# A change to a kernel

A Trainium2 kernel in raw Bass. Each change is traced through the code before it is run; then its result is given, and at the end why.

## The inputs

From the reference program:

~~~python
kernel_name = 'mk_adj_preln_d4_adj_r2_c7b0a1'
~~~

The reference program's inputs, by name, type and shape:

~~~text
x: float32 [8, 1024, 128]
adj: int32 [8, 1024, 1024]
L0_gnn_Wq: float32 [128, 128]
L0_gnn_bq: float32 [128]
L0_gnn_Wk: float32 [128, 128]
L0_gnn_bk: float32 [128]
L0_gnn_Wv: float32 [128, 128]
L0_gnn_bv: float32 [128]
L0_gnn_Wo: float32 [128, 128]
L0_gnn_bo: float32 [128]
L0_gnn_gamma: float32 [128]
L0_gnn_beta: float32 [128]
L1_gnn_weight: float32 [3, 128, 128]
L1_gnn_w_ih: float32 [384, 128]
L1_gnn_w_hh: float32 [384, 128]
L1_gnn_b_ih: float32 [384]
L1_gnn_b_hh: float32 [384]
L2_gnn_W: float32 [256, 128]
L2_gnn_b: float32 [128]
L3_gnn_w_rel1: float32 [2, 128, 128]
L3_gnn_w_root1: float32 [128, 128]
L3_gnn_b1: float32 [128]
L3_gnn_w_rel2: float32 [2, 128, 128]
L3_gnn_w_root2: float32 [128, 128]
L3_gnn_b2: float32 [128]
~~~

## The kernel

This version passes the check below. Parts that the changes do not touch are left out, as marked.

~~~python
import concourse.bass as bass
from concourse import mybir
from contextlib import ExitStack
P = 128
BATCH, NODES, DIM = 8, 1024, 128
TILES = NODES // P
HEADS = 4
HEAD = DIM // HEADS
HALF = 512
HALVES = NODES // HALF
PER_HALF = HALF // P
LAYERS = 3
# ... lines 13 to 16 left out
SLOTS = 25
FIXED = 6
BIG = 2.0 ** 100
EPS = 1e-5
F8_ONE = 0x38
FIRST_SLOTS = 39
RINGS = {"a": 4, "b": 3}
# ... lines 24 to 36 stand in the diff
            order.append(("a_mask", step // HEADS + 2))
        if step == 2:
            order.append(("a_beta",))
    rest = slots(FIRST_SLOTS, TILES * FIXED)
    cuts = [round(i * len(rest) / 9) for i in range(10)]
    rest = [rest[a:b] for a, b in zip(cuts, cuts[1:])]
    order += [("a_rinv",)] + rest[0] + [("a_outdeg", t) for t in range(4)] + [("a_y",)] + rest[1]
# ... lines 44 to 59 stand in the diff
    both = {"a_turnh": "ahT" + rest, "a_q": "q", "a_k": "k", "a_v": "v", "a_rinv": "rinvT", "a_y": "y",
            "b_turnh": "hT" + rest, "b_pool": "pool", "b_degrec": "degrec"}
    if name in both:
        return [f"{both[name]}_{j}" for j in range(HALVES)]
    if name in ("a_gather", "b_cgather"):
        u = "u" if name == "a_gather" else "cu"
        return [f"{u}{stage[1]}_{j}" for j in range(HALVES)] if stage[2] == 0 else []
    if name in ("a_natural", "b_cnatural"):
        return [("nat" if name == "a_natural" else "cnat") + rest]
    if name == "a_gates":
# ... lines 70 to 75 stand in the diff
        return [f"slot{rest}_{j}" for j in range(HALVES)]
    if name == "b_rank":
        return [f"rank_{rest}_{j}" for j in range(HALVES)]
    if name == "b_conv":
        return ["cy" + rest]
    return []
def turn_table(order):
    table = {}
    for stream in RINGS:
        names = [n for stage in order if stage[0].startswith(stream) for n in turns_of(stage)]
        table.update((name, (stream, i)) for i, name in enumerate(names))
    return table
def program(nc, A, out):
    f32, f16, bf16 = mybir.dt.float32, mybir.dt.float16, mybir.dt.bfloat16
# ... lines 90 to 93 left out
    AX = mybir.AxisListType
    ctx = ExitStack()
    with ctx:
        def sb(name, shape, dt):
            return ctx.enter_context(nc.sbuf_tensor(name, shape, dt))
        def sem(name):
            s = ctx.enter_context(nc.semaphore(name))
            sems.append(s)
            return s
# ... lines 103 to 109 stand in the diff
        whh = sb("whh", [P, GATES * DIM], f32)
        wmsgT = sb("wmsgT", [P, LAYERS, DIM], f32)
        wgate = sb("wgate", [P, LAYERS, GATES * DIM], f32)
        wpool = sb("wpool", [P, 2, DIM], f32)
        wroot = sb("wroot", [P, CONVS, DIM], f32)
        wrel = sb("wrel", [P, CONVS, DIM], f32)
        cols = sb("cols", [P, 10], f32)
        BQ, BK, BIH, BHH, BCONV = 0, 1, 2, 5, 8
# ... lines 118 to 121 left out
        ones_row = sb("ones_row", [P, NODES], f16)
        slotnum = sb("slotnum", [P, SLOTS + 1], f32)
        raw = sb("raw", [P, 2, NODES], i32)
        edge = sb("edge", [P, TILES, NODES], f16)
# ... lines 126 to 150 left out
        all_parts = probT[:, RING - 2:RING, :, :].rearrange("p a t n -> p (a t n)").bitcast(f16)\
            .rearrange("p (a n) -> p a n", a=4)
        parts = [[all_parts[:, 2 * i + a, :] for a in range(2)] for i in range(2)]
# ... lines 154 to 157 left out
        rwide = sb("rwide", [P, TILES, HEADS, HEAD], f32)
        qk32 = [attU, rwide[:, :, :, :].rearrange("p a b c -> p (a b c)")]
        uT = sb("uT", [P, NODES], f32)
        auT = attU
        gates = stack[:, :, :, :].rearrange("p a b c -> p (a b c)").bitcast(f32)\
            .rearrange("p (g n) -> p g n", g=8)
        R, X, Z, N = range(4)
# ... lines 165 to 171 stand in the diff
        extra_i = sb("extra_i", [1, TILES], i32)
        more_i = sb("more_i", [1, 1], i32)
        first_i = sb("first_i", [1, TILES], i32)
        outdeg = sb("outdeg", [P, TILES], f32)
# ... lines 176 to 183 left out
        S = AB[:, 0:2, :].rearrange("p a b -> p (a b)")
        PT = AB[:, 2:4, :]
        O = ctx.enter_context(nc.psum_tensor("O", [P, HALF], f32))
        G = ctx.enter_context(nc.psum_tensor("G", [P, RINGS["b"], HALF], f32))
        const_loaded = sem("const_loaded")
        ident_set = sem("ident_set")
# ... lines 190 to 203 left out
        ah_ready = sem("ah_ready")
        ynorm_ready, beta_added, ax_ready = sem("ynorm_ready"), sem("beta_added"), sem("ax_ready")
        ahead1_ready = sem("ahead1_ready")
        h_ready = sem("h_ready")
# ... lines 208 to 215 stand in the diff
        probT_ready = [sem(f"probT_ready{i}") for i in range(2)]
        summed, sum_kept = sem("summed"), sem("sum_kept")
        rwide_ready = sem("rwide_ready")
# ... lines 219 to 226 stand in the diff
        pooled = [sem(f"pooled{i}") for i in range(HALVES)]
        picked = [sem(f"picked{i}") for i in range(HALVES)]
        degwide_ready = sem("degwide_ready")
        pool_done = sem("pool_done")
# ... lines 231 to 233 left out
        with nc.Block() as block:
            LOADS = [(wq, A["wqT"]), (wk, A["wkT"]), (wv, A["wvT"]), (wo, A["woT"]), (wih, A["wihT"]),
                     (whh, A["whhT"]), (wmsgT, A["wmsgT"]), (wpool, A["wpool"]), (wroot, A["wroot"]),
                     (wrel, A["wrel"]), (cols, A["cols"]), (rows, A["rows"])]
            @block.sync
            def _(sp):
                for dst, src in LOADS:
                    sp.dma_start(dst[tuple([slice(None)] * len(dst.shape))], src).then_inc(const_loaded, 16)
            @block.gpsimd
# ... lines 243 to 259 stand in the diff
                pe.wait_ge(const_loaded, 16 * len(LOADS))
                for layer in range(LAYERS):
                    nc.tensor.matmul(G[:, layer, 0:GATES * DIM], wmsgT[:, layer, :], wih[:, :],
                                     start=True, stop=True).then_inc(wgate_made, 1)
            @block.vector
            def _(dve):
                dve.wait_ge(const_loaded, 16 * len(LOADS))
                nc.vector.tensor_scalar(cols[:, BQ:BQ + 1], cols[:, BQ:BQ + 1], HEAD ** -0.5, None, op0=ALU.mult)
                nc.vector.tensor_tensor(half_b[:, 0:2], cols[:, BIH:BIH + 2], cols[:, BHH:BHH + 2],
                                        op=ALU.add).then_inc(dve_small, 1)
                dve.wait_ge(dve_small, 1)
                nc.vector.tensor_scalar(half_b[:, 0:2], half_b[:, 0:2], 0.5, None, op0=ALU.mult)
                nc.vector.tensor_scalar(half_b[:, 2:3], cols[:, BHH + 2:BHH + 3], 0.5, None, op0=ALU.mult)
# ... lines 273 to 276 left out
        def stages(block, following, ahead, graph):
# ... lines 278 to 281 left out
            def halves(j):
                return slice(j * HALF, (j + 1) * HALF), slice(j * PER_HALF, (j + 1) * PER_HALF)
# ... lines 284 to 289 left out
            def wait_filled(eng, name):
                bank, before, full, _ = place_of(name)
                eng.wait_ge(full, before + 1)
                return bank
            def wait_drained(eng, *names):
                for name in names:
                    _, before, _, empty = place_of(name)
                    eng.wait_ge(empty, before + 1)
            def is_drained(ins, name):
                ins.then_inc(place_of(name)[3], 1)
            def used_before(stage, w, bank):
                names = [n for s in ORDER[:ORDER.index(stage)] if s[0].startswith(w) for n in turns_of(s)]
                return sum(1 for i in range(len(names)) if i % RINGS[w] == bank)
            @block.sync
            def _(sp):
                if graph is not None:
                    sp.dma_start(edge1[:, :, :], ahead1[:, :, :]).then_inc(edge1_ready, 16)
                if ahead is not None:
                    sp.dma_start(ax[:, :, :], A["x"][bass.ds(ahead, 1), :, :]
                                 .rearrange("o (t p) c -> p (o t) c", p=P)).then_inc(x_loaded, 16)
                    def load_tile(t):
                        if t >= 2:
                            sp.wait_ge(ahead1_ready, t - 1)
                            sp.wait_ge(barred_ready, t - 1)
                        sp.dma_start(raw[:, t % 2, :], A["adj"][bass.ds(ahead, 1), t * P:(t + 1) * P, :]
# ... lines 315 to 321 stand in the diff
                                         all_parts[HEAD * hd:HEAD * (hd + 1), q_part:2 + k_part + 1:2 + k_part - q_part, :])\
                                .then_inc(stacked[hd], 16)
                    for t in range(2, TILES):
                        load_tile(t)
                if following is not None:
                    if ahead is not None:
                        wait_filled(sp, f"ahT1_{HALVES - 1}")
                        sp.wait_ge(alow_ready, HALVES)
                    sp.dma_start(ah[:, :, :], A["x"][bass.ds(following, 1), :, :]
                                 .rearrange("o (t p) c -> p (o t) c", p=P)).then_inc(next_loaded, 16)
                if graph is not None:
                    wait_drained(sp, *(f"cnat{CONVS - 1}_{j}" for j in range(HALVES)))
                    sp.dma_start(out[bass.ds(graph, 1), :, :].rearrange("o (t p) c -> p (o t) c", p=P),
                                 h[:, :, :]).then_inc(stored, 16)
                    sp.wait_ge(stored, 16)
            @block.gpsimd
            def _(pool):
                def rstd_of(w, n):
                    pool.wait_ge(meanvar_ready[w], TILES * (n + 1))
                    nc.gpsimd.tensor_scalar(rstd[w][:, :], meanvar[w][:, :, 1], EPS, None,
                                            op0=ALU.add).then_inc(var_ready[w], 1)
# ... lines 343 to 345 left out
                def masks_ahead(t):
# ... lines 347 to 349 left out
                    nc.gpsimd.tensor_scalar(barred[:, t, :], raw[:, t % 2, :], 0.0, -BIG,
                                            op0=ALU.is_equal, op1=ALU.mult).then_inc(barred_ready, 1)
                    nc.gpsimd.tensor_scalar(ahead1[:, t, :], raw[:, t % 2, :], 1.0, F8_ONE,
                                            op0=ALU.is_equal, op1=ALU.mult).then_inc(ahead1_ready, 1)
                for stage in ORDER:
                    if stage[0] == "a_mask":
                        masks_ahead(stage[1])
                    elif stage == ("a_beta",):
                        pool.wait_ge(x_loaded, 16)
                        nc.gpsimd.tensor_tensor(ax[:, :, :], ax[:, :, :],
                                                rows[:, BETA:BETA + 1, :].to_broadcast([P, TILES, DIM]),
                                                op=ALU.add).then_inc(beta_added, 1)
                    elif stage[0] == "b_stats":
                        rstd_of(1, stage[1])
                    elif stage[0] == "a_stats":
                        rstd_of(0, stage[1])
                    elif stage[0] == "c_stats":
                        rstd_of(2, 0)
                    elif stage == ("a_maxdeg",):
# ... lines 369 to 376 stand in the diff
            def _(act):
                def affine(w, n, j, dst, src, func, done):
                    act.wait_ge(shift_ready[w], n + 1)
                    for t in range(j * PER_HALF, (j + 1) * PER_HALF):
                        nc.scalar.activation(dst[:, t, :], src[:, t, :], func, scale=rstd[w][:, t:t + 1],
                                             bias=shift[w][:, t:t + 1]).then_inc(done, 1)
                def high_part(dst, src, j, src_ready, count, done):
                    act.wait_ge(src_ready, count)
                    nc.scalar.activation(dst[:, halves(j)[1], :], src[:, halves(j)[1], :], ACT.Copy).then_inc(done, 1)
                def to_T(name, dst):
                    for j in range(HALVES):
                        bank = wait_filled(act, f"{name}_{j}")
                        is_drained(nc.scalar.activation(dst[:, halves(j)[0]], bank, ACT.Copy), f"{name}_{j}")
                def a_affine(j):
                    affine(0, 1, j, ah, ax, ACT.Relu, ah_ready)
# ... lines 392 to 398 stand in the diff
                    if s < STEPS:
                        act.wait_ge(masked_ready, s + 1)
                        if s >= 2:
                            act.wait_ge(turned[1], s - 1)
                        nc.scalar.activation(prob[:, s % 2, :], masked[:, s % 2, :], ACT.Exp, scale=-1.0,
                                             bias=negmax[:, s:s + 1], accum_out=rowsum[:, s:s + 1])\
                            .then_inc(probs_ready, 1)
                    if 1 <= s <= STEPS:
                        for j in range(2):
# ... lines 408 to 413 left out
                            nc.scalar.activation(probT[:, (s - 1) % RING, j * PER_HALF:(j + 1) * PER_HALF, :],
                                                 in_tiles(PT[:, j, :]), ACT.Copy).then_inc(probT_ready[j], 1)
                def a_outdeg(t):
# ... lines 417 to 419 left out
                    nc.scalar.activation(ignored[:, :], edge[:, t, :], ACT.Copy,
                                         accum_out=outdeg[:, t:t + 1]).then_inc(outdeg_ready, 1)
                def b_affine(n, j):
                    affine(1, n, j, h, x, ACT.Relu, h_ready)
                    high_part(high, h, j, h_ready, TILES * n + PER_HALF * (j + 1), high_ready)
                def a_gather(layer, k):
                    for j in range(HALVES) if k else ():
                        name = f"u{layer}_{j}"
                        is_drained(nc.scalar.activation(auT[:, halves(j)[0]], wait_filled(act, name), ACT.Copy), name)
                def a_gates(layer, j):
                    g = 4 * j
                    for name, place, func, b_ in (("r", R, ACT.Tanh, 0), ("hn", X, ACT.Identity, 2),
                                                  ("z", Z, ACT.Tanh, 1)):
                        bank = wait_filled(act, f"{name}{layer}_{j}")
                        is_drained(nc.scalar.activation(gates[:, g + place, :], bank, func, scale=0.5,
                                                        bias=half_b[:, b_:b_ + 1]), f"{name}{layer}_{j}")
                    wait_drained(act, f"in{layer}_{j}")
                    nc.scalar.activation(gates[:, g + N, :], gates[:, g + X, :], ACT.Tanh,
                                         bias=cols[:, BIH + 2:BIH + 3]).then_inc(act_gate, 1)
                def high_of(dst, j, name, done):
                    nc.scalar.activation(dst[:, halves(j)[1], :], in_tiles(wait_filled(act, name)),
                                         ACT.Copy).then_inc(done, 1)
                def a_edgeT(t):
                    if graph is not None:
# ... lines 444 to 449 stand in the diff
                    act.wait_ge(elu_dve, (c * HALVES + j) * 2 + 1)
                    nc.scalar.activation(elu[:, 2 * j, :], elu[:, 2 * j, :], ACT.Exp).then_inc(elu_act, 1)
                for stage in ORDER:
                    name, args = stage[0], stage[1:]
                    if name == "a_turnh":
                        to_T(f"ahT{args[0]}", ahT)
                    elif name in ("a_q", "a_k"):
                        a_part("qk".index(name[2]))
                    elif name == "a_step":
                        a_step(*args)
                    elif name == "a_ynorm":
                        for j in range(HALVES):
                            affine(0, 0, j, ah, ah, ACT.Identity, ynorm_ready)
                    elif name == "a_affine":
                        a_affine(*args)
                    elif name == "c_affine":
                        affine(2, 0, *args, ah, ah, ACT.Relu, next_ready)
                    elif name == "a_gather":
                        a_gather(*args)
                    elif name == "a_gates":
                        a_gates(*args)
                    elif name == "a_outdeg":
                        a_outdeg(*args)
                    elif name == "a_natural" and args[0] < LAYERS - 1:
                        high_of(ahigh, args[1], f"nat{args[0]}_{args[1]}", ahigh_ready)
                    elif name == "a_edgeT":
# ... lines 476 to 481 stand in the diff
                        b_degrec()
                    elif name == "b_conv":
                        b_conv(*args)
                    elif name == "b_cnatural" and args[0] < CONVS - 1:
                        high_of(high, args[1], f"cnat{args[0]}_{args[1]}", high_ready)
            @block.tensor
            def _(pe):
                def fill(name):
                    bank, before, _, empty = place_of(name)
                    if before:
                        pe.wait_ge(empty, before)
                    return bank
                def is_full(ins, name):
                    ins.then_inc(place_of(name)[2], 1)
                def turn_half(name, j, src):
                    bank = fill(name)
                    for t in range(PER_HALF):
                        last = nc.tensor.transpose(bank[:, t * P:(t + 1) * P], src(j * PER_HALF + t), ident[:, :])
# ... lines 500 to 502 left out
                def gather(name, k, parts, mask):
                    for j in range(HALVES):
                        bank = place_of(f"{name}_{j}")[0] if k else fill(f"{name}_{j}")
                        for t in range(k * PER_HALF, (k + 1) * PER_HALF):
                            for i, part in enumerate(parts):
                                last = nc.tensor.matmul(bank, part[:, t, :], mask[:, t, halves(j)[0]],
# ... lines 509 to 511 left out
                def a_turnh(n):
# ... lines 513 to 522 left out
                def a_v():
                    for j in range(HALVES):
                        bank = fill(f"v_{j}")
                        for t in range(PER_HALF):
                            last = nc.tensor.matmul(bank[:, t * P:(t + 1) * P], in_T(ahT)(j * PER_HALF + t), wv[:, :],
                                                    start=True, stop=True)
                        is_full(last, f"v_{j}")
                def scores(s):
# ... lines 531 to 538 left out
                    for j in range(HALVES):
                        last = nc.tensor.matmul(S[:, halves(j)[0]], qs[:, hd, t * P:(t + 1) * P],
                                                ks[:, hd, halves(j)[0]], start=True, stop=True)
                    last.then_inc(scores_ready, 1)
                def turn_probs(s):
                    pe.wait_ge(probs_ready, s + 1)
                    for j in range(2):
# ... lines 546 to 549 left out
                        for t in range(PER_HALF):
                            m = j * PER_HALF + t
                            last = nc.tensor.transpose(PT[:, j, t * P:(t + 1) * P],
                                                       prob[:, s % 2, m * P:(m + 1) * P], ident[:, :])
                        last.then_inc(turned[j], 1)
                def weigh(t, k):
# ... lines 556 to 562 left out
                    for m in range(k * PER_HALF, (k + 1) * PER_HALF):
                        for hd in range(HEADS):
                            last = nc.tensor.matmul(O[HEAD * hd:HEAD * (hd + 1), 0:P],
# ... lines 566 to 568 left out
                    if k:
                        last.then_inc(summed, 1)
# ... lines 571 to 587 left out
                def a_y():
                    for j in range(HALVES):
                        pe.wait_ge(att_ready, j + 1)
                        bank = fill(f"y_{j}")
                        for t in range(PER_HALF):
                            last = nc.tensor.matmul(bank[:, t * P:(t + 1) * P], in_T(attU)(j * PER_HALF + t), wo[:, :],
                                                    start=True, stop=True)
                        is_full(last, f"y_{j}")
                def b_turnh(n):
# ... lines 597 to 599 left out
                def a_gather(layer, k):
# ... lines 601 to 606 left out
                def a_gates(layer, j):
                    half = halves(j)[0]
# ... lines 609 to 611 left out
                    def gate(name, g, *sides):
                        bank = fill(f"{name}{layer}_{j}")
                        for k, (w, src) in enumerate(sides):
                            last = nc.tensor.matmul(bank, w[:, g * DIM:(g + 1) * DIM], src[:, half],
                                                    start=(k == 0), stop=(k == len(sides) - 1))
                        is_full(last, f"{name}{layer}_{j}")
# ... lines 618 to 622 left out
                def a_natural(layer, j):
                    pe.wait_ge(dve_gate, (layer * HALVES + j + 1) * 4)
                    turn_half(f"nat{layer}_{j}", j, in_T(ahT))
                def a_edgeT(t):
                    pe.wait_ge(limited, 1)
                    bank = fill(f"edgeT_{t}").bitcast(f16)
                    for n in range(TILES):
# ... lines 630 to 639 stand in the diff
                    return nc.tensor.matmul(bank, low[:, t, :], hot[:, half], start=False, stop=True)
                def b_slot(i):
                    if i == 0:
                        pe.wait_ge(low_ready, HALVES)
                    pe.wait_ge(onehot_ready, i + 1)
                    for j in range(HALVES):
                        name = f"slot{i}_{j}"
                        is_full(pick(fill(name), i // FIXED, halves(j)[0], onehot[:, i % 2, :]), name)
                def b_extra():
                    for bank in range(HALVES):
                        pe.wait_ge(drained["b"][bank], used_before(("b_extra",), "b", bank))
                    pe.wait_ge(table_ready, 3)
                    more = pe.value_load(more_i[0:1, 0:1], min_val=0, max_val=(SLOTS - FIXED) * TILES)
                    with pe.If(more > 0):
                        for t in range(TILES):
                            extra = pe.value_load(extra_i[0:1, t:t + 1], min_val=0, max_val=SLOTS - FIXED)
                            first = pe.value_load(first_i[0:1, t:t + 1], min_val=0, max_val=(SLOTS - FIXED) * TILES)
                            with pe.If(extra > 0):
                                with pe.Fori(0, extra) as k:
                                    pe.wait_ge(extra_ready, first + (k + 1))
                                    for j in range(HALVES):
                                        pick(G[:, j, :], t, halves(j)[0], onehot[:, 0, :]).then_inc(picked[j], 1)
                    pe.wait_ge(pool_done, 1)
                def b_pool():
                    wait_drained(pe, "hT0_0", "hT0_1")
                    for j in range(HALVES):
                        bank = fill(f"pool_{j}")
                        for t in range(PER_HALF):
                            o, n = bank[:, t * P:(t + 1) * P], j * PER_HALF + t
                            nc.tensor.matmul(o, in_T(hT)(n), wpool[:, 0, :], start=True, stop=False)
                            last = nc.tensor.matmul(o, in_T(uT)(n), wpool[:, 1, :], start=False, stop=True)
                        is_full(last, f"pool_{j}")
                def b_degree():
                    pe.wait_ge(edge1_ready, 16)
                    bank = fill("degcol")
                    for t in range(TILES):
                        for n in range(TILES):
                            last = nc.tensor.matmul(bank[:, t:t + 1], edge1[:, n, t * P:(t + 1) * P].bitcast(f8),
                                                    ones16[:, 0:1], start=(n == 0), stop=(n == TILES - 1))
                    is_full(last, "degcol")
                def b_degrec():
# ... lines 681 to 683 left out
                def b_cgather(c, k):
# ... lines 685 to 689 left out
                def b_conv(c, j):
# ... lines 691 to 693 left out
                    bank, half = fill(f"cy{c}_{j}"), halves(j)[0]
                    nc.tensor.matmul(bank, wroot[:, c, :], hT[:, half], start=True, stop=False)
                    is_full(nc.tensor.matmul(bank, wrel[:, c, :], uT[:, half], start=False, stop=True), f"cy{c}_{j}")
                def b_cnatural(c, j):
                    pe.wait_ge(elu_dve, (c * HALVES + j) * 2 + 2)
                    turn_half(f"cnat{c}_{j}", j, in_T(hT))
                for stage in ORDER:
# ... lines 701 to 717 left out
                    elif name == "a_gather":
                        a_gather(*args)
                    elif name == "a_gates":
                        a_gates(*args)
                    elif name == "a_natural":
                        a_natural(*args)
                    elif name == "a_edgeT":
# ... lines 725 to 730 stand in the diff
                        b_slot(*args)
                    elif name == "b_extra":
                        b_extra()
                    elif name == "b_pool":
                        b_pool()
                    elif name == "b_degree":
                        b_degree()
                    elif name == "b_degrec":
                        b_degrec()
                    elif name == "b_cgather":
                        b_cgather(*args)
                    elif name == "b_conv":
                        b_conv(*args)
                    elif name == "b_cnatural":
                        b_cnatural(*args)
            @block.vector
            def _(dve):
# ... lines 748 to 758 left out
                def shift_of(w, n):
                    dve.wait_ge(rstd_ready[w], n + 1)
                    nc.vector.scalar_tensor_tensor(shift[w][:, :], meanvar[w][:, :, 0], -1.0, rstd[w][:, :],
                                                   op0=ALU.mult, op1=ALU.mult).then_inc(shift_ready[w], 1)
                def add_row(name, dst, row):
                    for j in range(HALVES):
                        bank = wait_filled(dve, f"{name}_{j}")
                        is_drained(nc.vector.tensor_tensor(
                            dst[:, halves(j)[1], :], in_tiles(bank),
                            rows[:, row:row + 1, :].to_broadcast([P, PER_HALF, DIM]), op=ALU.add), f"{name}_{j}")
                def a_stats(n):
                    if n == 0:
                        wait_drained(dve, "y_0", "y_1")
# ... lines 772 to 784 stand in the diff
                        dve.wait_ge(barred_ready, s // HEADS + 1)
                        if s >= 2:
                            dve.wait_ge(probs_ready, s - 1)
                        nc.vector.tensor_tensor_reduce(out=masked[:, s % 2, :], in0=S[:, :],
                                                       in1=barred[:, s // HEADS, :], scale=-1.0, scalar=3.0e38,
                                                       op0=ALU.add, op1=ALU.min,
                                                       accum_out=negmax[:, s:s + 1]).then_inc(masked_ready, 1)
# ... lines 792 to 800 left out
                def a_rinv():
# ... lines 802 to 804 left out
                    nc.vector.tensor_copy(rwide[:, :, :, :].rearrange("p a b c -> p (a b) c"),
                                          rinv[:, :].unsqueeze(2).to_broadcast([P, STEPS, HEAD])).then_inc(rwide_ready, 1)
                    dve.wait_ge(sum_kept, TILES)
                    for j in range(HALVES):
                        half, name = halves(j)[0], f"rinvT_{j}"
                        nc.vector.tensor_tensor(attU[:, half], attU[:, half], wait_filled(dve, name),
                                                op=ALU.mult).then_inc(att_ready, 1)
# ... lines 812 to 825 left out
                def low_part(dst, src, highs, j, high_is, count, done):
                    dve.wait_ge(high_is, count)
                    nc.vector.tensor_tensor(dst[:, halves(j)[1], :], src[:, halves(j)[1], :], highs[:, halves(j)[1], :],
                                            op=ALU.subtract).then_inc(done, 1)
# ... lines 830 to 833 left out
                def b_affine(n, j):
# ... lines 835 to 837 left out
                def a_gates(layer, j):
                    g, half, step = 4 * j, halves(j)[0], (layer * HALVES + j) * 4
                    wait_drained(dve, f"r{layer}_{j}", f"hn{layer}_{j}")
                    nc.vector.scalar_tensor_tensor(gates[:, g + X, :], gates[:, g + R, :], 1.0, gates[:, g + X, :],
                                                   op0=ALU.add, op1=ALU.mult).then_inc(dve_gate, 1)
                    dve.wait_ge(dve_gate, step + 1)
                    is_drained(nc.vector.tensor_tensor(gates[:, g + X, :], gates[:, g + X, :],
                                                       wait_filled(dve, f"in{layer}_{j}"), op=ALU.add),
                               f"in{layer}_{j}")
                    dve.wait_ge(act_gate, layer * HALVES + j + 1)
                    nc.vector.tensor_tensor(gates[:, g + R, :], ahT[:, half], gates[:, g + N, :],
                                            op=ALU.subtract).then_inc(dve_gate, 1)
                    dve.wait_ge(dve_gate, step + 2)
                    nc.vector.scalar_tensor_tensor(gates[:, g + R, :], gates[:, g + Z, :], 1.0, gates[:, g + R, :],
                                                   op0=ALU.add, op1=ALU.mult).then_inc(dve_gate, 1)
                    dve.wait_ge(dve_gate, step + 3)
                    nc.vector.scalar_tensor_tensor(ahT[:, half], gates[:, g + R, :], 0.5, gates[:, g + N, :],
                                                   op0=ALU.mult, op1=ALU.add).then_inc(dve_gate, 1)
                def low_of(dst, highs, j, name, high_is, high_count):
                    bank, tiles = in_tiles(wait_filled(dve, name)), halves(j)[1]
                    dve.wait_ge(high_is, high_count + j)
                    is_drained(nc.vector.tensor_tensor(dst[:, tiles, :], bank, highs[:, tiles, :],
                                                       op=ALU.subtract), name)
                def add_to(dst, src, j, name):
                    bank, tiles = in_tiles(wait_filled(dve, name)), halves(j)[1]
                    is_drained(nc.vector.tensor_tensor(dst[:, tiles, :], src[:, tiles, :], bank, op=ALU.add), name)
                def a_maxdeg():
                    dve.wait_ge(outdeg_ready, TILES)
                    nc.vector.tensor_reduce(maxdeg[:, :], outdeg[:, :], axis=AX.X, op=ALU.max).then_inc(outdeg_ready, 1)
                def a_limit():
                    last = f"u{LAYERS - 1}"
                    wait_filled(dve, f"{last}_0")
                    wait_filled(dve, f"{last}_1")
# ... lines 871 to 873 left out
                    with dve.If(most > SLOTS):
                        for t in range(TILES):
                            nc.vector.tensor_tensor_scan(count[:, :], ones_row[:, :], edge[:, t, :], 0.0, ALU.mult,
                                                         ALU.add).then_inc(limit_step, 1)
                            dve.wait_ge(limit_step, 2 * t + 1)
                            nc.vector.scalar_tensor_tensor(edge[:, t, :], count[:, :], float(SLOTS), edge[:, t, :],
# ... lines 880 to 895 stand in the diff
                                                 op0=ALU.add, op1=ALU.max))
                    link(nc.vector.tensor_tensor_scan(first_f[:, :], ones_row[0:1, 0:TILES], slots_all[0:1, :], 0.0,
                                                      ALU.mult, ALU.add))
                    nc.vector.tensor_copy(extra_i[:, :], slots_all[0:1, :]).then_inc(table_ready, 1)
                    nc.vector.tensor_copy(more_i[:, :], first_f[:, TILES - 1:TILES]).then_inc(table_ready, 1)
                    nc.vector.tensor_tensor(first_i[:, :], first_f[:, :], slots_all[0:1, :],
                                            op=ALU.subtract).then_inc(table_ready, 1)
# ... lines 903 to 908 stand in the diff
                def b_slot(i):
                    if i + 1 < TILES * FIXED:
                        if i:
                            wait_filled(dve, f"slot{i - 1}_{HALVES - 1}")
                        set_onehot(i + 1)
                    for j in range(HALVES):
                        half, name = halves(j)[0], f"slot{i}_{j}"
                        if i:
                            wait_drained(dve, f"slot{i - 1}_{j}")
                        is_drained(nc.vector.tensor_tensor(uT[:, half], uT[:, half], wait_filled(dve, name),
                                                           op=ALU.max), name)
                def b_extra():
                    wait_drained(dve, *(f"slot{TILES * FIXED - 1}_{j}" for j in range(HALVES)))
                    dve.wait_ge(table_ready, 3)
# ... lines 923 to 925 left out
                    with dve.If(more > 0):
                        for t in range(TILES):
                            extra = dve.value_load(extra_i[0:1, t:t + 1], min_val=0, max_val=SLOTS - FIXED)
                            first = dve.value_load(first_i[0:1, t:t + 1], min_val=0, max_val=(SLOTS - FIXED) * TILES)
                            with dve.If(extra > 0):
                                with dve.Fori(0, extra) as k:
# ... lines 932 to 936 left out
                                    for j in range(HALVES):
                                        half = halves(j)[0]
# ... lines 939 to 945 left out
                def b_pool():
# ... lines 947 to 950 left out
                def b_degree():
                    is_drained(nc.vector.tensor_scalar(deg[:, :], wait_filled(dve, "degcol")[:, 0:TILES], 1.0, None,
# ... lines 953 to 957 left out
                def b_cgather(c, k):
                    for j in range(HALVES) if k else ():
                        bank, half = wait_filled(dve, f"cu{c}_{j}"), halves(j)[0]
                        wait_drained(dve, f"degrec_{j}")
                        is_drained(nc.vector.tensor_tensor(uT[:, half], bank, degrec[:, half], op=ALU.mult),
                                   f"cu{c}_{j}")
                def b_conv(c, j):
                    bias, half, name = cols[:, BCONV + c:BCONV + c + 1], halves(j)[0], f"cy{c}_{j}"
# ... lines 966 to 968 left out
                    is_drained(nc.vector.tensor_scalar(elu[:, 2 * j + 1, :], bank, bias, 0.0, op0=ALU.add,
# ... lines 970 to 972 left out
                    nc.vector.scalar_tensor_tensor(hT[:, half], elu[:, 2 * j, :], -1.0, elu[:, 2 * j + 1, :],
                                                   op0=ALU.add, op1=ALU.add).then_inc(elu_dve, 1)
                for stage in ORDER:
# ... lines 976 to 999 left out
                    elif name == "a_gates":
                        a_gates(*args)
                    elif name == "a_natural":
# ... lines 1003 to 1008 left out
                    elif name == "a_limit":
                        a_limit()
                    elif name == "b_stats":
# ... lines 1012 to 1019 stand in the diff
                        b_slot(*args)
                    elif name == "b_extra":
                        b_extra()
                    elif name == "b_pool":
                        b_pool()
                    elif name == "b_degree":
                        b_degree()
                    elif name == "b_cgather":
                        b_cgather(*args)
                    elif name == "b_conv":
                        b_conv(*args)
                    elif name == "b_cnatural":
# ... lines 1032 to 1068 left out
    arrays, args = {}, {}
# ... lines 1070 to 1072 left out
        args[name] = nc.dram_tensor(f"in_{name}_dram", v.shape, mybir.dt.from_np(v.dtype), kind="ExternalInput").ap()
# ... lines 1074 to 1077 left out
~~~

## The check

Each version is built for the chip and then run in the instruction-level simulator with its race detector on. The run must end, and the outputs must be finite and agree with the reference within bounds. A version can fail by a data race, a semaphore race, a deadlock, NaN or inf, wrong values, a read of memory that it has not written, or a refusal by the build. The simulator fills memory that was never written with NaN and refuses most reads of bytes that still belong to an earlier tile.

## Change 1, to the kernel above

~~~diff
--- before.py
+++ after.py
@@ -24,13 +24,15 @@
 def slots(first, last):
     return [("b_slot", i) for i in range(first, last)]
 def order_of():
-    order = [("b_stats", 0), ("a_turnh", 0), ("a_q",), ("a_mask", 0), ("a_k",), ("b_rank", 0), ("b_rank", 1),
-             ("b_affine", 0, 0), ("a_v",), ("b_affine", 0, 1), ("b_turnh", 0)] \
-        + [("b_rank", t) for t in range(2, TILES)] + [("b_table",), ("a_mask", 1)]
+    order = [("b_counts",), ("b_stats", 0), ("a_turnh", 0), ("a_q",), ("a_k",), ("a_mask", 0), ("b_rank", 0),
+             ("b_affine", 0, 0), ("a_v",), ("b_affine", 0, 1), ("b_rank", 1), ("b_turnh", 0), ("b_table",),
+             ("a_mask", 1)]
     order += slots(0, 1)
     taken = 1
     for step in range(STEPS + 3):
         upto = 1 + (step + 1) * (FIRST_SLOTS - 1) // (STEPS + 3)
+        if step < TILES - 2:
+            order.append(("b_rank", step + 2))
         order += [("a_step", step)] + slots(taken, upto) + [("a_turn", step)]
         taken = upto
         if step % HEADS == 0 and step // HEADS + 2 < TILES:
@@ -44,16 +46,16 @@
     order += [("a_stats", 0)] + [("a_outdeg", t) for t in range(4, TILES)] + [("a_maxdeg",)] + rest[2] + [("a_ynorm",)] + rest[3] + rest[4]
     order += [("a_gain",), ("a_stats", 1)] + rest[5] + [("a_affine", 0)] + rest[6] + [("a_affine", 1)] \
         + rest[7] + [("a_turnh", 1)] + rest[8]
-    order += [("a_gather", 0, 0), ("a_gather", 0, 1), ("b_extra",), ("b_pool",), ("a_gates", 0, 0), ("b_stats", 1),
-              ("b_degree",), ("a_gates", 0, 1), ("a_natural", 0, 0), ("b_degrec",), ("a_gather", 1, 0),
-              ("b_affine", 1, 0), ("a_natural", 0, 1), ("b_affine", 1, 1), ("a_gather", 1, 1), ("a_gates", 1, 0),
+    order += [("a_gather", 0, 0), ("a_gather", 0, 1), ("b_extra",), ("b_pool",), ("a_gates", 0, 0), ("a_gates", 0, 1),
+              ("a_natural", 0, 0), ("b_stats", 1), ("a_gather", 1, 0), ("b_degree",), ("a_natural", 0, 1),
+              ("b_affine", 1, 0), ("b_degrec",), ("a_gather", 1, 1), ("b_affine", 1, 1), ("a_gates", 1, 0),
               ("b_cgather", 0, 0), ("a_natural", 1, 0), ("a_gates", 1, 1), ("b_cgather", 0, 1), ("b_turnh", 1),
               ("a_gather", 2, 0), ("b_conv", 0, 0), ("a_natural", 1, 1), ("b_conv", 0, 1), ("a_gather", 2, 1),
-              ("a_limit",), ("a_gates", 2, 0), ("b_cnatural", 0, 0), ("b_cnatural", 0, 1), ("c_stats",),
-              ("b_cgather", 1, 0), ("a_natural", 2, 0), ("b_cgather", 1, 1), ("c_affine", 0), ("a_gates", 2, 1),
-              ("c_affine", 1), ("b_conv", 1, 0), ("b_conv", 1, 1), ("a_edgeT", 0), ("a_edgeT", 1), ("a_edgeT", 2),
-              ("a_natural", 2, 1), ("b_cnatural", 1, 0), ("b_cnatural", 1, 1)] \
-        + [("a_edgeT", t) for t in range(3, TILES)]
+              ("b_cnatural", 0, 0), ("b_cnatural", 0, 1), ("a_limit",), ("a_gates", 2, 0), ("c_stats",),
+              ("a_edgeT", 0), ("b_cgather", 1, 0), ("a_edgeT", 1), ("a_natural", 2, 0), ("b_cgather", 1, 1),
+              ("a_edgeT", 2), ("c_affine", 0), ("a_gates", 2, 1), ("b_conv", 1, 0), ("a_edgeT", 3), ("b_conv", 1, 1),
+              ("c_affine", 1), ("a_edgeT", 4), ("a_edgeT", 5), ("a_natural", 2, 1), ("b_cnatural", 1, 0),
+              ("b_cnatural", 1, 1), ("a_edgeT", 6), ("a_edgeT", 7)]
     return order
 def turns_of(stage):
     name, rest = stage[0], "_".join(map(str, stage[1:]))
@@ -70,6 +72,8 @@
         return [g + rest for g in ("r", "hn", "in", "z")]
     if name == "a_edgeT":
         return ["edgeT_" + rest]
+    if name == "b_counts":
+        return ["counts"]
     if name == "b_degree":
         return ["degcol"]
     if name == "b_slot":
@@ -103,7 +107,7 @@
         sems = []
         ident = sb("ident", [P, P], f32)
         ident16 = sb("ident16", [P, P], f16)
-        upto = sb("upto", [P, P], f16)
+        before = sb("before", [P, P], f16)
         ones16 = sb("ones16", [P, P], f16)
         wq, wk, wv, wo = (sb(n, [P, DIM], f32) for n in ("wq", "wk", "wv", "wo"))
         wih = sb("wih", [P, GATES * DIM], f32)
@@ -165,7 +169,6 @@
         elu = sb("elu", [P, 4, HALF], f32)
         edgeT = sb("edgeT", [P, TILES, NODES], f16)
         onehot = sb("onehot", [P, 2, NODES], f16)
-        maxrank = sb("maxrank", [P, TILES, HALVES], f32)
         slots_f = sb("slots_f", [P, TILES], f32)
         slots_all = sb("slots_all", [P, TILES], f32)
         first_f = sb("first_f", [1, TILES], f32)
@@ -208,8 +211,7 @@
         high_ready, low_ready = sem("high_ready"), sem("low_ready")
         ahigh_ready, alow_ready = sem("ahigh_ready"), sem("alow_ready")
         hT_ready = sem("hT_ready")
-        qk32_ready = sem("qk32_ready")
-        part_high = sem("part_high")
+        part_high, part_low = sem("part_high"), sem("part_low")
         stacked = [sem(f"stacked{hd}") for hd in range(HEADS)]
         scores_ready, masked_ready, probs_ready = sem("scores_ready"), sem("masked_ready"), sem("probs_ready")
         turned = [sem(f"turned{i}") for i in range(2)]
@@ -219,8 +221,7 @@
         att_ready = sem("att_ready")
         act_gate = sem("act_gate")
         dve_gate = sem("dve_gate")
-        edgeT_ready, rank_ready, slots_summed, slots_known, table_ready = (
-            sem("edgeT_ready"), sem("rank_ready"), sem("slots_summed"), sem("slots_known"), sem("table_ready"))
+        slots_known, table_ready = sem("slots_known"), sem("table_ready")
         limit_step, limited = sem("limit_step"), sem("limited")
         onehot_ready = sem("onehot_ready")
         extra_ready = sem("extra_ready")
@@ -243,17 +244,20 @@
             def _(pool):
                 nc.gpsimd.memset(ident[:, :], 0.0).then_inc(ident_set, 1)
                 nc.gpsimd.memset(ident16[:, :], 0.0).then_inc(ident_set, 1)
-                nc.gpsimd.memset(upto[:, :], 0.0).then_inc(ident_set, 1)
+                nc.gpsimd.memset(before[:, :], 0.0).then_inc(ident_set, 1)
                 nc.gpsimd.memset(ones16[:, :], 1.0)
                 nc.gpsimd.memset(minus_half[:, :], -0.5)
                 nc.gpsimd.memset(ones_row[:, :], 1.0)
                 for k in range(SLOTS + 1):
-                    nc.gpsimd.memset(slotnum[:, k:k + 1], float(k + 1))
+                    nc.gpsimd.memset(slotnum[:, k:k + 1], float(2 * k + 1))
                 pool.wait_ge(ident_set, 3)
                 for m in (ident, ident16):
                     nc.gpsimd.affine_select(out=m[:, :], in_=m[:, :], compare_op=ALU.not_equal, fill=1.0,
                                             base=0, pattern=[[-1, P]], channel_multiplier=1).then_inc(ident_set, 1)
-                nc.gpsimd.affine_select(out=upto[:, :], in_=upto[:, :], compare_op=ALU.is_gt, fill=1.0,
+                nc.gpsimd.affine_select(out=before[:, :], in_=before[:, :], compare_op=ALU.is_ge, fill=2.0,
+                                        base=0, pattern=[[-1, P]], channel_multiplier=1).then_inc(ident_set, 1)
+                pool.wait_ge(ident_set, 6)
+                nc.gpsimd.affine_select(out=before[:, :], in_=before[:, :], compare_op=ALU.not_equal, fill=1.0,
                                         base=0, pattern=[[-1, P]], channel_multiplier=1).then_inc(ident_set, 1)
             @block.tensor
             def _(pe):
@@ -315,7 +319,7 @@
                                      .rearrange("o p m -> p (o m)")).then_inc(raw_loaded[t % 2], 16)
                     load_tile(0)
                     load_tile(1)
-                    wait_drained(sp, *(f"{w}_{j}" for w in "qk" for j in range(HALVES)))
+                    sp.wait_ge(part_low, 2 * HALVES)
                     for hd in range(HEADS):
                         for block_, (q_part, k_part) in enumerate(((0, 0), (1, 0), (0, 1), (1, 1))):
                             sp.dma_start(stack[HEAD * block_:HEAD * (block_ + 1), :, hd, :],
@@ -369,8 +373,8 @@
                         pool.wait_ge(outdeg_ready, TILES + 1)
                         nc.gpsimd.partition_all_reduce(maxdeg_all[:, :], maxdeg[:, :], P,
                                                        bass.bass_isa.ReduceOp.max).then_inc(maxdeg_ready, 1)
-                    elif stage == ("b_rank", TILES - 1):
-                        pool.wait_ge(slots_summed, 1)
+                    elif stage == ("b_counts",):
+                        wait_drained(pool, "counts")
                         nc.gpsimd.partition_all_reduce(slots_all[:, :], slots_f[:, :], P,
                                                        bass.bass_isa.ReduceOp.max).then_inc(slots_known, 1)
             @block.scalar
@@ -392,7 +396,11 @@
                     high_part(ahigh, ah, j, ah_ready, PER_HALF * (j + 1), ahigh_ready)
                 def a_part(i):
                     for j in range(HALVES):
-                        act.wait_ge(qk32_ready, HALVES * i + j + 1)
+                        name = f"{'qk'[i]}_{j}"
+                        is_drained(nc.scalar.activation(qk32[i][:, halves(j)[0]], wait_filled(act, name), ACT.Identity,
+                                                        scale=(HEAD ** -0.5, 1.0)[i], bias=cols[:, BQ + i:BQ + i + 1]),
+                                   name)
+                        wait_drained(act, name)
                         nc.scalar.activation(parts[i][0][:, halves(j)[0]], qk32[i][:, halves(j)[0]],
                                              ACT.Copy).then_inc(part_high, 1)
                 def a_step(s):
@@ -444,6 +452,11 @@
                         act.wait_ge(pool_done, 1)
                     bank = wait_filled(act, f"edgeT_{t}")
                     is_drained(nc.scalar.activation(edgeT[:, t, :], bank.bitcast(f16), ACT.Copy), f"edgeT_{t}")
+                def b_rank(t):
+                    for j in range(HALVES):
+                        name = f"rank_{t}_{j}"
+                        is_drained(nc.scalar.activation(edgeT[:, t, halves(j)[0]], wait_filled(act, name), ACT.Copy),
+                                   name)
                 def b_degrec():
                     to_T("degrec", degrec)
                 def b_conv(c, j):
@@ -476,6 +489,8 @@
                         a_edgeT(*args)
                     elif name == "b_affine":
                         b_affine(*args)
+                    elif name == "b_rank":
+                        b_rank(*args)
                     elif name == "b_turnh":
                         to_T(f"hT{args[0]}", hT)
                     elif name == "b_degrec":
@@ -630,10 +645,18 @@
                         last = nc.tensor.transpose(bank[:, n * P:(n + 1) * P], edge[:, n, t * P:(t + 1) * P],
                                                    ident16[:, :])
                     is_full(last, f"edgeT_{t}")
+                def b_counts():
+                    bank = fill("counts")
+                    for t in range(TILES):
+                        for n in range(TILES):
+                            last = nc.tensor.matmul(bank[:, t * TILES + n:t * TILES + n + 1],
+                                                    edgeT[:, t, n * P:(n + 1) * P], ones16[:, 0:1],
+                                                    start=True, stop=True)
+                    is_full(last, "counts")
                 def b_rank(t):
                     for j in range(HALVES):
                         bank = fill(f"rank_{t}_{j}")
-                        is_full(nc.tensor.matmul(bank, upto[:, :], edgeT[:, t, halves(j)[0]],
+                        is_full(nc.tensor.matmul(bank, before[:, :], edgeT[:, t, halves(j)[0]],
                                                  start=True, stop=True), f"rank_{t}_{j}")
                 def pick(bank, t, half, hot):
                     nc.tensor.matmul(bank, high[:, t, :], hot[:, half], start=True, stop=False)
@@ -725,6 +748,8 @@
                         a_edgeT(*args)
                     elif name == "b_turnh":
                         b_turnh(*args)
+                    elif name == "b_counts":
+                        b_counts()
                     elif name == "b_rank":
                         b_rank(*args)
                     elif name == "b_slot":
@@ -772,13 +797,10 @@
                     mean_and_var(0, n, (ah, ax)[n])
                 def a_part(i):
                     for j in range(HALVES):
-                        half, name = halves(j)[0], f"{'qk'[i]}_{j}"
-                        nc.vector.tensor_scalar(qk32[i][:, half], wait_filled(dve, name), (HEAD ** -0.5, 1.0)[i],
-                                                cols[:, BQ + i:BQ + i + 1], op0=ALU.mult,
-                                                op1=ALU.add).then_inc(qk32_ready, 1)
+                        half = halves(j)[0]
                         dve.wait_ge(part_high, HALVES * i + j + 1)
-                        is_drained(nc.vector.tensor_tensor(parts[i][1][:, half], qk32[i][:, half], parts[i][0][:, half],
-                                                           op=ALU.subtract), name)
+                        nc.vector.tensor_tensor(parts[i][1][:, half], qk32[i][:, half], parts[i][0][:, half],
+                                                op=ALU.subtract).then_inc(part_low, 1)
                 def a_step(s):
                     if s < STEPS:
                         dve.wait_ge(scores_ready, s + 1)
@@ -880,16 +902,10 @@
                                                            op0=ALU.is_le, op1=ALU.mult).then_inc(limit_step, 1)
                             dve.wait_ge(limit_step, 2 * t + 2)
                     dve.sem_inc(limited, 1)
-                def b_rank(t):
-                    for j in range(HALVES):
-                        here = edgeT[:, t, halves(j)[0]]
-                        is_drained(nc.vector.tensor_tensor_reduce(
-                            out=here, in0=wait_filled(dve, f"rank_{t}_{j}"), in1=here, scale=1.0, scalar=0.0,
-                            op0=ALU.mult, op1=ALU.max, accum_out=maxrank[:, t, j:j + 1]), f"rank_{t}_{j}")
-                    if t == TILES - 1:
-                        wait_drained(dve, *(f"rank_{t}_{j}" for t in range(TILES) for j in range(HALVES)))
-                        nc.vector.tensor_tensor(slots_f[:, :], maxrank[:, :, 0], maxrank[:, :, 1],
-                                                op=ALU.max).then_inc(slots_summed, 1)
+                def b_counts():
+                    is_drained(nc.vector.tensor_reduce(
+                        slots_f[:, :], wait_filled(dve, "counts")[:, 0:TILES * TILES]
+                        .rearrange("p (t n) -> p t n", t=TILES), axis=AX.X, op=ALU.max), "counts")
                 def b_table():
                     dve.wait_ge(slots_known, 1)
                     link(nc.vector.tensor_scalar(slots_all[0:1, :], slots_all[0:1, :], -float(FIXED), 0.0,
@@ -903,6 +919,8 @@
                     link(nc.vector.memset(uT[:, :], 0.0))
                     set_onehot(0)
                 def set_onehot(i):
+                    if i % FIXED == 0:
+                        wait_drained(dve, *(f"rank_{i // FIXED}_{j}" for j in range(HALVES)))
                     nc.vector.tensor_scalar(onehot[:, i % 2, :], edgeT[:, i // FIXED, :],
                                             slotnum[:, i % FIXED:i % FIXED + 1], None,
                                             op0=ALU.is_equal).then_inc(onehot_ready, 1)
@@ -1012,8 +1030,8 @@
                         mean_and_var(1, args[0], x)
                     elif name == "b_affine":
                         b_affine(*args)
-                    elif name == "b_rank":
-                        b_rank(*args)
+                    elif name == "b_counts":
+                        b_counts()
                     elif name == "b_table":
                         b_table()
                     elif name == "b_slot":
~~~

### Trace

1. Hunks in order.
 - `order_of`: adds `b_counts`, spreads `b_rank` over the steps, reorders the tail.
 - `turns_of`: one "b" turn, `counts`.
 - Buffers: `upto` becomes `before`; `maxrank` goes.
 - Semaphores: `part_low` added; `qk32_ready`, `edgeT_ready`, `rank_ready`, `slots_summed` go.
 - Setup: `slotnum` becomes 2k+1; `before` is made by two `affine_select`s.
 - SP: waits `part_low` instead of the q/k drains.
 - Pool: slot reduction moves to `b_counts`.
 - ACT: scales q/k, and copies the rank banks into `edgeT`.
 - PE: `b_counts`; rank matmul with `before`.
 - DVE: loses scaling and rank work, gains a reduce and rank waits in `set_onehot`.

2. Setup matrix. The affine value is p-q. `is_ge` keeps 0 for p>=q and fills 2.0 for p<q; `not_equal` then fills 1.0 at p=q. Increments: three memsets, two identities, one select make 6, and `pool.wait_ge(ident_set, 6)` sits before the in-place second select. All six must have arrived, so the read-modify-write across cores is ordered. The count then reaches 7. No printed line waits on it elsewhere.

3. Does the new encoding pick the same neighbours? out[q] = sum over p of before[p,q]*edgeT[p] = 2*(edges earlier) + here. An edge that is k-th from zero gives 2k+1; a non-edge gives an even number. `slotnum` column 0 is 1, column 5 is 11, column 25 is 51. `is_equal` therefore hits only the k-th edge, without the old mask multiply. The largest value is 255, exact in f16. The column choice of `b_extra` lies in left-out lines; the column count is unchanged.

4. Counts. `lhsT` is `edgeT[:, t, n*P:(n+1)*P]`, [128,128] f16; rhs is `ones16[:, 0:1]`, written in setup; the output is one column, t*8+n, from 0 to 63, within one bank. Each has `start=True`: the bits of the bank are cleared, not the data, and no column accumulates, so the repeated clears are harmless, as the Trainium skill's PSUM page states of `first_mm`. The reduce over n of the [p,8,8] view gives `slots_f` [P,8], then Pool takes the maximum over partitions. That equals the former maximum inclusive rank per tile. The DVE may read PSUM; Pool reads only SBUF `slots_f`, after `wait_drained(pool, "counts")`.

5. Can ACT overwrite `edgeT` before counts or rank has read it? `b_rank` on ACT waits for `rank_t_j` full. The PE issued the counts matmuls first, and the Trainium skill's tensor engine page says matmuls start and end in program order, so the rank increment implies the counts reads ended. Half 1 of the rank matmul reads other bytes than the half-0 copy writes.

6. Does the DVE read `edgeT` before ranks replace the 0/1 values? `set_onehot(0)` in `b_table` waits on rank_0 drains. `set_onehot(6)`, called in slot 5, waits on rank_1; `set_onehot(42)`, in slot 41, waits on rank_7. Indices within a tile reuse the wait. The extras come after slot 47, so every tile has been waited for.

7. Could those waits deadlock? First "b" turns by bank: counts 0, rank0 on 1 and 2, rank1 on 0 and 1, hT0 on 2 and 0, slot0 on 1 and 2, rank2 on 0 and 1. Rank2_1 needs slot0_0 drained by the DVE, which stands earlier in the order. `b_rank` 2 to 7 come at steps 0 to 5; slots taken by the end of step 5 are about seven, while rank 2 is needed at slot 11 and rank 7 at slot 41. Every wait on a "b" turn points to an earlier stage or the same one, so in-order queues likely advance.

8. Is a mixed drainer of one bank a semaphore race? On bank 1, rank0_0 is drained by ACT, rank1_1 by ACT, slot0_0 by DVE, rank2_1 by ACT. `fill` makes the PE wait for `empty >= before` prior to each refill, and the next drainer waits for full. Increments on each bank are serial. Late waits such as rank_7 from slot 41 find a larger count already reached.

9. q/k. ACT writes `qk32[i]`, incrementing the drain, then `wait_drained(act, name)` orders its own read. The DVE subtract waits `part_high` HALVES*i+j+1: 1, 2, 3, 4. It increments `part_low` to 4, which SP needs. Those four increments imply all high and low halves are written. The arithmetic scale*in+bias equals the old multiply-add; `BQ` was prescaled in setup. A later `rwide` write is on the DVE in a_rinv, and `attU` is refilled only downstream of scores, hence after stacking. Bank reuse after the drain is safe, since the copies read SBUF.

10. Name question: does `before` get shadowed? In `fill`, `wait_filled` and `wait_drained` it is local to the nested function; PE's `b_rank` assigns no such name, so it takes the matrix. The `place_of` body is left out.

11. Tail order. `a_natural(0,0)` precedes `a_gather(1,0)`; `a_natural(0,1)` precedes `a_gather(1,1)`. Both `b_affine(1,*)` precede `b_cgather(0,*)` halves and `b_turnh(1)`; `b_degree` precedes `b_degrec`, which precedes the cgather drain needing it. `a_edgeT(0)` follows `a_limit`, whose `limited` it awaits, and ACT awaits `pool_done` before overwriting `edgeT`, from the early `b_pool` region. Between the two gather halves of a layer only one extra "a" turn appears, nat, so four banks suffice; between the cgather halves only "a" turns intervene. All eight `edgeT` turns and eight ranks are present once.

12. Weighing: no step leads to a fault. The riskiest new access is the ACT overwrite of `edgeT` beneath PE reads and DVE one-hot reads; `wait_filled(act, name)` closes the first, and the `wait_drained(dve, ...)` in `set_onehot` the second. The forecast is a pass, with the left-out lines as the remaining doubt.

Verdict before the run: it passes the check (chance of passing: 85 in 100).

### Result

The version passed the check.

## Why change 1 passed

A near version deadlocked:

~~~text
DeadlockException: Deadlock detected!
simulate(): machine quiescent with 27 timeline(s) still parked — deadlock:
  core 0 I-2417: parked on SemWait { wait: SyncWait { sync_type: semaphore, id: 114, ant_name: Some("filled_a1"), wait_mode: sem_ge_imm, wait_value: Some(4), wait_reg: None }, receive_overhead_ns: 0 }
  core 0 I-2469: parked on SemWait { wait: SyncWait { sync_type: semaphore, id: 130, ant_name: Some("meanvar_ready_a"), wait_mode: sem_ge_imm, wait_value: Some(8), wait_reg: None }, receive_overhead_ns: 35 }
[cut]
~~~

From that version to this one:

~~~diff
--- before.py
+++ after.py
@@ -453,4 +453,9 @@
                     bank = wait_filled(act, f"edgeT_{t}")
                     is_drained(nc.scalar.activation(edgeT[:, t, :], bank.bitcast(f16), ACT.Copy), f"edgeT_{t}")
+                def b_rank(t):
+                    for j in range(HALVES):
+                        name = f"rank_{t}_{j}"
+                        is_drained(nc.scalar.activation(edgeT[:, t, halves(j)[0]], wait_filled(act, name), ACT.Copy),
+                                   name)
                 def b_degrec():
                     to_T("degrec", degrec)
@@ -485,4 +490,6 @@
                     elif name == "b_affine":
                         b_affine(*args)
+                    elif name == "b_rank":
+                        b_rank(*args)
                     elif name == "b_turnh":
                         to_T(f"hT{args[0]}", hT)
~~~

The easiest place to break was the new owner of the rank banks. The change moves `rank_{t}_{j}` from the DVE to ACT, while `set_onehot` on the DVE now waits on it: `wait_drained(dve, *(f"rank_{i // FIXED}_{j}" ...))`. Something must therefore drain those banks. The line that does so is `is_drained(nc.scalar.activation(edgeT[:, t, halves(j)[0]], wait_filled(act, name), ACT.Copy), name)`, reached only through `elif name == "b_rank": b_rank(*args)` in the ACT loop.

The near version differs only by lacking both. Traced from the code: the "b" ring puts counts on bank 0, rank0 on 1 and 2, rank1 on 0 and 1. PE can fill `rank_1_0` after counts drains, then `fill("rank_1_1")` waits on bank 1, which nobody drained, so PE stops. The DVE stops in `set_onehot(0)` inside `b_table`.

The two printed waits, `filled_a1` at 4 and `meanvar_ready_a` at 8, are likely victims: the second matches `rstd_of(0, 0)` on Pool, `TILES * (0 + 1)`, waiting for statistics the stopped DVE never makes. The message is cut and names neither stopped wait. The rule, from the code: each ring turn needs exactly one engine that drains it.

The trace in hindsight. The forecast was right. Steps 7 and 8 decided it: bank rotation recounts as printed, and step 8 names ACT as the rank drainer, which is what the near version lost. The trace never cites the ACT dispatch line `elif name == "b_rank":` that makes this true. Recounted: `ident_set` reaches 7; ranks 2 to 7 stand at steps 0 to 5; `set_onehot(12)` is in slot 11 and `set_onehot(42)` in slot 41; `part_low` reaches 4. Step 9's "`attU` is refilled only downstream of scores", step 10's `place_of` and step 11's `pool_done` rest on left-out lines; step 7's "Every wait" reaches beyond the printed ones. The simulator pass settles these for the simulated run; a chip run is not run.

To carry over. When a change hands the draining of a shared ring's banks to another engine, check that this engine both defines the stage and dispatches it in its loop, and that one drain increment exists for each turn.
